# Hot-table lookups moved from three bf16 parts to two float32r parts and widened to six tables, with fills moved between engines and the last tiles' MLP stages reordered

A Trainium2 kernel in raw Bass, reviewed for correctness before it was run.

## The reference

~~~python
import numpy as np
import jax
import jax.numpy as jnp
def _softmax(x, axis=-1):
    return jax.nn.softmax(x, axis=axis)
def _gelu(x):
    return jax.nn.gelu(x, approximate=True)
def _silu(x):
    return jax.nn.silu(x)
def _sigmoid(x):
    return jax.nn.sigmoid(x)
def _layernorm(x, axis=-1, eps=1e-05):
    m = jnp.mean(x, axis=axis, keepdims=True)
    v = jnp.var(x, axis=axis, keepdims=True)
    return (x - m) / jnp.sqrt(v + eps)
def _scatter_add(tgt, idx, src, axis=0):
    return tgt.at[idx].add(src)
def _segment_sum(src, seg, n):
    return jax.ops.segment_sum(src, seg, n)
kernel_name = 'mk_dlrm_tower_d1_rec_r8_c60c62'
def setup_inputs(seed: int=0):
    np.random.seed(seed)
    _w = jnp.asarray
    def _rec_inputs():
        import jax
        import jax.numpy as jnp
        _tk = jax.random.key(seed)
        ids = jnp.stack([jax.random.randint(jax.random.fold_in(_tk, 200 + f), (512,), 0, v, jnp.int32) for f, v in enumerate([1250, 1250, 1000, 1000, 1250, 12500, 1250, 1000, 1250, 12500, 1250, 1000, 1250, 12500, 1000, 12500, 12500, 125000, 12500, 1250, 12500, 1250, 1250, 1250, 1000, 1000])], axis=1)
        tbl_0 = 0.05 * jax.random.normal(jax.random.fold_in(_tk, 500 + 0), (1250, 128), jnp.float32)
        tbl_1 = 0.05 * jax.random.normal(jax.random.fold_in(_tk, 500 + 1), (1250, 128), jnp.float32)
        tbl_2 = 0.05 * jax.random.normal(jax.random.fold_in(_tk, 500 + 2), (1000, 128), jnp.float32)
        tbl_3 = 0.05 * jax.random.normal(jax.random.fold_in(_tk, 500 + 3), (1000, 128), jnp.float32)
        tbl_4 = 0.05 * jax.random.normal(jax.random.fold_in(_tk, 500 + 4), (1250, 128), jnp.float32)
        tbl_5 = 0.05 * jax.random.normal(jax.random.fold_in(_tk, 500 + 5), (12500, 128), jnp.float32)
        tbl_6 = 0.05 * jax.random.normal(jax.random.fold_in(_tk, 500 + 6), (1250, 128), jnp.float32)
        tbl_7 = 0.05 * jax.random.normal(jax.random.fold_in(_tk, 500 + 7), (1000, 128), jnp.float32)
        tbl_8 = 0.05 * jax.random.normal(jax.random.fold_in(_tk, 500 + 8), (1250, 128), jnp.float32)
        tbl_9 = 0.05 * jax.random.normal(jax.random.fold_in(_tk, 500 + 9), (12500, 128), jnp.float32)
        tbl_10 = 0.05 * jax.random.normal(jax.random.fold_in(_tk, 500 + 10), (1250, 128), jnp.float32)
        tbl_11 = 0.05 * jax.random.normal(jax.random.fold_in(_tk, 500 + 11), (1000, 128), jnp.float32)
        tbl_12 = 0.05 * jax.random.normal(jax.random.fold_in(_tk, 500 + 12), (1250, 128), jnp.float32)
        tbl_13 = 0.05 * jax.random.normal(jax.random.fold_in(_tk, 500 + 13), (12500, 128), jnp.float32)
        tbl_14 = 0.05 * jax.random.normal(jax.random.fold_in(_tk, 500 + 14), (1000, 128), jnp.float32)
        tbl_15 = 0.05 * jax.random.normal(jax.random.fold_in(_tk, 500 + 15), (12500, 128), jnp.float32)
        tbl_16 = 0.05 * jax.random.normal(jax.random.fold_in(_tk, 500 + 16), (12500, 128), jnp.float32)
        tbl_17 = 0.05 * jax.random.normal(jax.random.fold_in(_tk, 500 + 17), (125000, 128), jnp.float32)
        tbl_18 = 0.05 * jax.random.normal(jax.random.fold_in(_tk, 500 + 18), (12500, 128), jnp.float32)
        tbl_19 = 0.05 * jax.random.normal(jax.random.fold_in(_tk, 500 + 19), (1250, 128), jnp.float32)
        tbl_20 = 0.05 * jax.random.normal(jax.random.fold_in(_tk, 500 + 20), (12500, 128), jnp.float32)
        tbl_21 = 0.05 * jax.random.normal(jax.random.fold_in(_tk, 500 + 21), (1250, 128), jnp.float32)
        tbl_22 = 0.05 * jax.random.normal(jax.random.fold_in(_tk, 500 + 22), (1250, 128), jnp.float32)
        tbl_23 = 0.05 * jax.random.normal(jax.random.fold_in(_tk, 500 + 23), (1250, 128), jnp.float32)
        tbl_24 = 0.05 * jax.random.normal(jax.random.fold_in(_tk, 500 + 24), (1000, 128), jnp.float32)
        tbl_25 = 0.05 * jax.random.normal(jax.random.fold_in(_tk, 500 + 25), (1000, 128), jnp.float32)
        _rk = jax.random.fold_in(_tk, 7)
        r_dense_features = -0.000520686 + 1.00062 * jax.random.normal(jax.random.fold_in(_rk, 101), (512, 128), jnp.float32)
        W_top1 = 0.0405887 * jax.random.normal(jax.random.fold_in(_tk, 801), (607, 512), jnp.float32)
        W_top2 = 0.0441942 * jax.random.normal(jax.random.fold_in(_tk, 802), (512, 256), jnp.float32)
        W_top3 = 0.0625 * jax.random.normal(jax.random.fold_in(_tk, 803), (256, 1), jnp.float32)
        b_top1 = jnp.zeros((512,), jnp.float32)
        b_top2 = jnp.zeros((256,), jnp.float32)
        return (r_dense_features, ids, tbl_0, tbl_1, tbl_2, tbl_3, tbl_4, tbl_5, tbl_6, tbl_7, tbl_8, tbl_9, tbl_10, tbl_11, tbl_12, tbl_13, tbl_14, tbl_15, tbl_16, tbl_17, tbl_18, tbl_19, tbl_20, tbl_21, tbl_22, tbl_23, tbl_24, tbl_25, W_top1, b_top1, W_top2, b_top2, W_top3)
    r_dense_features, ids, tbl_0, tbl_1, tbl_2, tbl_3, tbl_4, tbl_5, tbl_6, tbl_7, tbl_8, tbl_9, tbl_10, tbl_11, tbl_12, tbl_13, tbl_14, tbl_15, tbl_16, tbl_17, tbl_18, tbl_19, tbl_20, tbl_21, tbl_22, tbl_23, tbl_24, tbl_25, W_top1, b_top1, W_top2, b_top2, W_top3 = _rec_inputs()
    def _L0_rec_setup():
        import jax, jax.numpy as jnp
        import numpy as np
        B, F, D = (2048, 26, 128)
        key = jax.random.key(seed)
        k1, k2 = jax.random.split(key)
        dense_features = jax.random.normal(k1, (B, D), dtype=jnp.float32)
        sparse_values = jax.random.normal(k2, (B, F, D), dtype=jnp.float32)
        return {'dense_features': dense_features, 'sparse_values': sparse_values}
    _L0_rec_all = _L0_rec_setup()
    _L0_rec_in = {k: v for k, v in _L0_rec_all.items() if k in ()}
    del _L0_rec_all
    return {'r_dense_features': r_dense_features, 'ids': ids, 'tbl_0': tbl_0, 'tbl_1': tbl_1, 'tbl_2': tbl_2, 'tbl_3': tbl_3, 'tbl_4': tbl_4, 'tbl_5': tbl_5, 'tbl_6': tbl_6, 'tbl_7': tbl_7, 'tbl_8': tbl_8, 'tbl_9': tbl_9, 'tbl_10': tbl_10, 'tbl_11': tbl_11, 'tbl_12': tbl_12, 'tbl_13': tbl_13, 'tbl_14': tbl_14, 'tbl_15': tbl_15, 'tbl_16': tbl_16, 'tbl_17': tbl_17, 'tbl_18': tbl_18, 'tbl_19': tbl_19, 'tbl_20': tbl_20, 'tbl_21': tbl_21, 'tbl_22': tbl_22, 'tbl_23': tbl_23, 'tbl_24': tbl_24, 'tbl_25': tbl_25, 'W_top1': W_top1, 'b_top1': b_top1, 'W_top2': W_top2, 'b_top2': b_top2, 'W_top3': W_top3}
def reference(r_dense_features, ids, tbl_0, tbl_1, tbl_2, tbl_3, tbl_4, tbl_5, tbl_6, tbl_7, tbl_8, tbl_9, tbl_10, tbl_11, tbl_12, tbl_13, tbl_14, tbl_15, tbl_16, tbl_17, tbl_18, tbl_19, tbl_20, tbl_21, tbl_22, tbl_23, tbl_24, tbl_25, W_top1, b_top1, W_top2, b_top2, W_top3):
    import jax
    import jax.numpy as jnp
    def _L0_rec_ref(dense_features, sparse_values):
        import jax, jax.numpy as jnp
        import numpy as np
        B, F, D = (2048, 26, 128)
        sd = jnp.einsum('bfd,bd->bf', sparse_values, dense_features)
        ss = jnp.einsum('bfd,bgd->bfg', sparse_values, sparse_values)
        iu, ju = jnp.triu_indices(F, k=1)
        pairs = ss[:, iu, ju]
        return jnp.concatenate([dense_features, sd, pairs], axis=1)
    e = jnp.stack([tbl_0[ids[:, 0]], tbl_1[ids[:, 1]], tbl_2[ids[:, 2]], tbl_3[ids[:, 3]], tbl_4[ids[:, 4]], tbl_5[ids[:, 5]], tbl_6[ids[:, 6]], tbl_7[ids[:, 7]], tbl_8[ids[:, 8]], tbl_9[ids[:, 9]], tbl_10[ids[:, 10]], tbl_11[ids[:, 11]], tbl_12[ids[:, 12]], tbl_13[ids[:, 13]], tbl_14[ids[:, 14]], tbl_15[ids[:, 15]], tbl_16[ids[:, 16]], tbl_17[ids[:, 17]], tbl_18[ids[:, 18]], tbl_19[ids[:, 19]], tbl_20[ids[:, 20]], tbl_21[ids[:, 21]], tbl_22[ids[:, 22]], tbl_23[ids[:, 23]], tbl_24[ids[:, 24]], tbl_25[ids[:, 25]]], axis=1)
    z = _L0_rec_ref(r_dense_features, e)
    z = z.reshape(z.shape[0], -1)
    h = jnp.concatenate([z, r_dense_features], axis=1)
    h = jnp.maximum(h @ W_top1 + b_top1, 0.0)
    h = jnp.maximum(h @ W_top2 + b_top2, 0.0)
    y = h @ W_top3
    return y
_drawn_inputs = setup_inputs
def setup_inputs(seed=0):
    import zlib
    import numpy as np
    out = dict(_drawn_inputs(seed))
    spreads = {'b_top1': (0.0, 0.1), 'b_top2': (0.0, 0.1)}
    factors = {}
    for name, (base, spread) in spreads.items():
        noise = np.random.default_rng([zlib.crc32(name.encode()), seed]).standard_normal(out[name].shape)
        drawn = base * np.exp(spread * noise) if base else spread * noise
        out[name] = jnp.asarray(drawn.astype(out[name].dtype))
    for name, factor in factors.items():
        out[name] = (out[name] * factor).astype(out[name].dtype)
    return out
~~~

## The kernel before

This version passed the check below.

~~~python
def dlrm_tower(nc, r_dense_features, ids, ids_cols, tables, W_top1, b_top1, W_top2, b_top2, W_top3, out):
    import concourse.bass as bass
    from concourse import mybir
    from contextlib import ExitStack
    fp32 = mybir.dt.float32
    i32 = mybir.dt.int32
    fp16 = mybir.dt.float16
    bf16 = mybir.dt.bfloat16
    ALU = mybir.AluOpType
    ACT = mybir.ActivationFunctionType
    P = 128
    B, F = ids.shape
    D = tables[0].shape[1]
    H1, H2 = W_top2.shape
    NT = B // P
    QUAD = 32
    SPG = P // QUAD
    NV = F + 1
    DENSE = F
    GPT = P // SPG
    GPB = 8
    NG = GPT // GPB
    NC = -(-F // SPG)
    N1 = H1 // P
    N2 = H2 // P
    M = QUAD * (SPG - 1) + NV
    ONE = NV
    HOT = [25, 24, 14, 11]
    HC = 8
    HP = tables[HOT[0]].shape[0] // HC
    assert all(tables[f].shape[0] == HP * HC <= 2048 for f in HOT) and HP <= P
    HS = HP // 16 * 16
    NH = len(HOT)
    SLOTS = [[21, 22, 23, DENSE], [17, 18, 19, 20], [12, 13, 15, 16], [8, 9, 10], [4, 5, 6, 7], [0, 1, 2, 3]]
    NQ = len(SLOTS)
    assert sorted(sum(SLOTS, HOT)) == list(range(NV))
    def runs(q):
        found = []
        for at, slot in enumerate(SLOTS[q]):
            if found and found[-1][1] + found[-1][2] == slot:
                found[-1][2] += 1
            else:
                found.append([at, slot, 1])
        return found
    def width(j):
        return len(range(j, F, SPG))
    with ExitStack() as ctx:
        def sb(name, shape, dt=fp32):
            return ctx.enter_context(nc.sbuf_tensor(name, shape, dt))
        def ps(name, shape):
            return ctx.enter_context(nc.psum_tensor(name, shape, fp32))
        def sem(name):
            return ctx.enter_context(nc.semaphore(name))
        ids_sb = sb("ids_sb", [P, NT, F], i32)
        dense = sb("dense", [P, NT, D])
        emb = sb("emb", [P, 2, F, D])
        vecT = sb("vecT", [P, B, QUAD])
        pairs = sb("pairs", [P, NC, B])
        w1_pair = sb("w1_pair", [P, NC, H1])
        w1_dense = sb("w1_dense", [P, 2, H1])
        w1_sum = sb("w1_sum", [P, H1])
        w2 = sb("w2", [P, N1, H2])
        w3 = sb("w3", [P, N2])
        b2 = sb("b2", [P, N2])
        h1T = sb("h1T", [P, N1, B])
        h2T = sb("h2T", [P, N2, B])
        y = sb("y", [1, P, NT])
        ident = sb("ident", [P, P])
        row_int = sb("row_int", [HP, HC], i32)
        row_of = sb("row_of", [HP, HC])
        hot_ids = sb("hot_ids", [P, 2, B], i32)
        hot_idh = sb("hot_idh", [HP, 2, B], fp16)
        one_hot = sb("one_hot", [HP, 2, HC, B], bf16)
        hot_tab = sb("hot_tab", [HP, 2, HC, D])
        hot_rest = sb("hot_rest", [HP, HC, D])
        hot_part = sb("hot_part", [HP, 2, 3, HC, D], bf16)
        tp = [ps(f"tp{i}", [P, 4, P]) for i in range(2)]
        gram = [ps(f"gram{i}", [P, GPB, P]) for i in range(2)]
        mlp1 = ps("mlp1", [P, N1, P])
        mlp2 = ps("mlp2", [P, 4, P])
        ids_in = sem("ids_in")
        dense_in = sem("dense_in")
        gathered = [[sem(f"gathered{t}_{q}") for q in range(NQ)] for t in range(NT)]
        hot_ids_in = [sem(f"hot_ids_in{k}") for k in range(NH)]
        hot_tab_in = [sem(f"hot_tab_in{k}") for k in range(NH)]
        rows_int = sem("rows_int")
        rows_set = sem("rows_set")
        idh_set = sem("idh_set")
        one_hot_set = sem("one_hot_set")
        high_set = sem("high_set")
        rest_set = sem("rest_set")
        mid_set = sem("mid_set")
        low_set = sem("low_set")
        hot_done = sem("hot_done")
        hot_set = sem("hot_set")
        w1_in = sem("w1_in")
        wd_in = sem("wd_in")
        w23_in = sem("w23_in")
        w1_zero = sem("w1_zero")
        pads_set = sem("pads_set")
        ident_zero = sem("ident_zero")
        ident_set = sem("ident_set")
        wsum_set = sem("wsum_set")
        transposed = sem("transposed")
        vec_set = sem("vec_set")
        gram_done = sem("gram_done")
        pairs_act = sem("pairs_act")
        pairs_dve = sem("pairs_dve")
        mlp1_done = sem("mlp1_done")
        h1_act = sem("h1_act")
        h1_dve = sem("h1_dve")
        mlp2_done = sem("mlp2_done")
        h2_set = sem("h2_set")
        mlp3_done = sem("mlp3_done")
        y_set = sem("y_set")
        y_out = sem("y_out")
        block = ctx.enter_context(nc.Block())
        @block.sync
        def _(sp):
            sp.dma_start(ids_sb[:], ids.rearrange("(p t) f -> p t f", t=NT)).then_inc(ids_in, 16)
            def load_hot(k):
                table = tables[HOT[k]].rearrange("(p c) d -> p c d", c=HC)
                if k >= 2:
                    sp.wait_ge(idh_set, k - 1)
                col = ids_cols[HOT[k]:HOT[k] + 1, :]
                sp.dma_start(hot_ids[:, k % 2, :], col.to_broadcast([P, B])).then_inc(hot_ids_in[k], 16)
                if k >= 2:
                    sp.wait_ge(rest_set, k - 1)
                sp.dma_start(hot_tab[0:HS, k % 2], table[0:HS]).then_inc(hot_tab_in[k], 16)
                sp.dma_start(hot_tab[HS:HP, k % 2], table[HS:HP]).then_inc(hot_tab_in[k], 16)
            load_hot(0)
            load_hot(1)
            sp.dma_start(dense[:], r_dense_features.rearrange("(p t) d -> p t d", t=NT)).then_inc(dense_in, 16)
            sp.dma_start(w1_dense[:, 0], W_top1[0:D, :]).then_inc(wd_in, 16)
            sp.dma_start(w1_dense[:, 1], W_top1[W_top1.shape[0] - D:, :]).then_inc(wd_in, 16)
            for k in range(2, NH):
                load_hot(k)
            sp.wait_ge(w1_zero, 1)
            row = D + F
            for i in range(F):
                j, c = i % SPG, i // SPG
                if i < F - 1:
                    n = F - 1 - i
                    sp.dma_start(w1_pair[QUAD * j + i + 1:QUAD * j + F, c, :],
                                 W_top1[row:row + n, :]).then_inc(w1_in, 16)
                    row += n
            for j in range(SPG):
                n = width(j)
                sp.dma_start(w1_pair[QUAD * j + DENSE:QUAD * j + DENSE + 1, 0:n, :],
                             W_top1[D + j:D + j + SPG * (n - 1) + 1:SPG, :].rearrange("(o c) n -> o c n", o=1)
                             ).then_inc(w1_in, 16)
            sp.dma_start(w1_pair[ONE:ONE + 1, 0, :], b_top1.rearrange("(o n) -> o n", o=1)).then_inc(w1_in, 16)
            sp.dma_start(w2[:], W_top2.rearrange("(k p) n -> p k n", p=P)).then_inc(w23_in, 16)
            with nc.allow_non_contiguous_dma(reason="two short columns"):
                sp.dma_start(w3[:], W_top3.rearrange("(k p) o -> p (k o)", p=P)).then_inc(w23_in, 16)
                sp.dma_start(b2[:], b_top2.rearrange("(k p) -> p k", p=P)).then_inc(w23_in, 16)
            sp.wait_ge(y_set, NT)
            sp.dma_start(out.rearrange("(o b) n -> o (b n)", o=1), y[:].rearrange("o p t -> o (p t)")).then_inc(y_out, 16)
            sp.wait_ge(y_out, 16)
        W1_LOADS = (F - 1) + SPG + 1
        @block.gpsimd
        def _(pool):
            nc.gpsimd.memset(ident[:], 0.0).then_inc(ident_zero, 1)
            pool.wait_ge(ident_zero, 1)
            nc.gpsimd.affine_select(out=ident[:], in_=ident[:], compare_op=ALU.not_equal, fill=1.0,
                                    base=0, pattern=[[-1, P]], channel_multiplier=1).then_inc(ident_set, 1)
            nc.gpsimd.iota(row_int[:], [[1, HC]], base=0, channel_multiplier=HC).then_inc(rows_int, 1)
            pool.wait_ge(ids_in, 16)
            for t in range(NT):
                for q, slots in enumerate(SLOTS):
                    if t >= 2:
                        pool.wait_ge(transposed, (t - 2) * NQ + q + 1)
                    for f in slots:
                        if f == DENSE:
                            continue
                        nc.gpsimd.indirect_dma_start(emb[:, t % 2, f, :], None, tables[f],
                                                     bass.IndirectOffsetOnAxis(ids_sb[:, t, f:f + 1], 0)
                                                     ).then_inc(gathered[t][q], 16)
        def hot_psum(k):
            return gram[k // 2 % 2][:, 4 * (k % 2):4 * (k % 2) + 4, :]
        def h1_psum(t, half):
            return (tp[0][:, 0:2] if t == NT - 1 and half else mlp1[:, 2 * half:2 * half + 2])
        def h2_psum(t, k):
            return (tp[1][:, 0] if t == NT - 1 and k else mlp2[:, k])
        def pair_copy(engine, t, g, s, j):
            n = width(j)
            src = gram[(t * NG + g) % 2][QUAD * s:QUAD * s + NV, :, s * F + j:s * F + j + SPG * (n - 1) + 1:SPG]
            b0 = t * P + g * GPB * SPG + s
            dst = pairs[QUAD * j:QUAD * j + NV, 0:n, b0:b0 + SPG * (GPB - 1) + 1:SPG].rearrange("p c g -> p g c")
            return engine(dst, src)
        @block.scalar
        def _(act):
            def split_hot(k):
                act.wait_ge(hot_tab_in[k], 32)
                if k >= 2:
                    act.wait_ge(hot_done, k - 1)
                nc.scalar.copy(hot_part[:, k % 2, 0], hot_tab[:, k % 2]).then_inc(high_set, 1)
                act.wait_ge(rest_set, k + 1)
                nc.scalar.copy(hot_part[:, k % 2, 1], hot_rest[:]).then_inc(mid_set, 1)
            def hot_out(k):
                act.wait_ge(hot_done, k + 1)
                nc.scalar.copy(vecT[:, :, HOT[k]], hot_psum(k).rearrange("d t p -> d (t p)")).then_inc(hot_set, 1)
            def slots_out(t, q):
                act.wait_ge(transposed, t * NQ + q + 1)
                for at, slot, n in runs(q):
                    last = nc.scalar.copy(vecT[:, t * P:(t + 1) * P, slot:slot + n].rearrange("p b s -> p s b"),
                                          tp[(t * NQ + q) % 2][:, at:at + n, :])
                last.then_inc(vec_set, 1)
            def pairs_out(t, g):
                act.wait_ge(gram_done, t * NG + g + 1)
                for s in range(2):
                    for j in range(SPG):
                        last = pair_copy(nc.scalar.copy, t, g, s, j)
                last.then_inc(pairs_act, 1)
            def h2_out(t, k):
                act.wait_ge(mlp2_done, N2 * t + k + 1)
                act.wait_ge(w23_in, 48)
                nc.scalar.activation(h2T[:, k, t * P:(t + 1) * P], h2_psum(t, k), ACT.Relu,
                                     bias=b2[:, k:k + 1]).then_inc(h2_set, 1)
            split_hot(0)
            split_hot(1)
            slots_out(0, 0)
            hot_out(0)
            split_hot(2)
            slots_out(0, 1)
            hot_out(1)
            split_hot(3)
            slots_out(0, 2)
            slots_out(0, 3)
            hot_out(2)
            slots_out(0, 4)
            hot_out(3)
            slots_out(0, 5)
            act.wait_ge(pads_set, 2)
            for t in range(1, NT):
                slots_out(t, 0)
                pairs_out(t - 1, 0)
                pairs_out(t - 1, 1)
                slots_out(t, 1)
                pairs_out(t - 1, 2)
                pairs_out(t - 1, 3)
                slots_out(t, 2)
                slots_out(t, 3)
                for k in range(N2):
                    h2_out(t - 1, k)
                slots_out(t, 4)
                slots_out(t, 5)
            for g in range(NG):
                pairs_out(NT - 1, g)
            act.wait_ge(mlp1_done, 2 * NT - 1)
            nc.scalar.activation(h1T[:, 0:2, (NT - 1) * P:], h1_psum(NT - 1, 0), ACT.Relu).then_inc(h1_act, 1)
            for k in range(N2):
                h2_out(NT - 1, k)
        @block.vector
        def _(dve):
            dve.wait_ge(rows_int, 1)
            nc.vector.tensor_copy(row_of[:], row_int[:]).then_inc(rows_set, 1)
            dve.wait_ge(rows_set, 1)
            def make_one_hot(k):
                dve.wait_ge(hot_ids_in[k], 16)
                nc.vector.tensor_copy(hot_idh[:, k % 2], hot_ids[0:HP, k % 2]).then_inc(idh_set, 1)
                dve.wait_ge(idh_set, k + 1)
                if k >= 2:
                    dve.wait_ge(hot_done, k - 1)
                for c in range(HC):
                    last = nc.vector.tensor_scalar(one_hot[:, k % 2, c], hot_idh[:, k % 2],
                                                   row_of[:, c:c + 1], None, ALU.is_equal)
                last.then_inc(one_hot_set, 1)
            def split_rest(k):
                if k > 0:
                    dve.wait_ge(low_set, k)
                dve.wait_ge(high_set, k + 1)
                nc.vector.tensor_tensor(hot_rest[:], hot_tab[:, k % 2], hot_part[:, k % 2, 0],
                                        ALU.subtract).then_inc(rest_set, 1)
            def split_low(k):
                dve.wait_ge(mid_set, k + 1)
                nc.vector.tensor_tensor(hot_part[:, k % 2, 2], hot_rest[:], hot_part[:, k % 2, 1],
                                        ALU.subtract).then_inc(low_set, 1)
            split_rest(0)
            make_one_hot(0)
            split_low(0)
            split_rest(1)
            make_one_hot(1)
            split_low(1)
            nc.vector.memset(w1_pair[:], 0.0).then_inc(w1_zero, 1)
            split_rest(2)
            make_one_hot(2)
            split_low(2)
            nc.vector.memset(vecT[:, :, NV:QUAD], 0.0).then_inc(pads_set, 1)
            split_rest(3)
            make_one_hot(3)
            split_low(3)
            nc.vector.memset(pairs[:], 1.0).then_inc(pads_set, 1)
            dve.wait_ge(wd_in, 32)
            nc.vector.tensor_tensor(w1_sum[:], w1_dense[:, 0], w1_dense[:, 1], ALU.add).then_inc(wsum_set, 1)
            dve.wait_ge(pads_set, 2)
            for t in range(NT):
                for g in range(NG):
                    dve.wait_ge(gram_done, t * NG + g + 1)
                    for s in range(2, SPG):
                        for j in range(SPG):
                            last = pair_copy(nc.vector.tensor_copy, t, g, s, j)
                    last.then_inc(pairs_dve, 1)
                dve.wait_ge(mlp1_done, 2 * (t + 1))
                for half in range(2):
                    if half == 1 or t < NT - 1:
                        last = nc.vector.tensor_scalar_max(h1T[:, 2 * half:2 * half + 2, t * P:(t + 1) * P],
                                                           h1_psum(t, half), 0.0)
                last.then_inc(h1_dve, 1)
                dve.wait_ge(mlp3_done, t + 1)
                nc.vector.tensor_copy(y[:, :, t], mlp2[0:1, N2, :]).then_inc(y_set, 1)
        @block.tensor
        def _(pe):
            def transposes(t, q):
                k = t * NQ + q
                if k >= 2:
                    pe.wait_ge(vec_set, k - 1)
                pe.wait_ge(gathered[t][q], 16 * sum(slot != DENSE for slot in SLOTS[q]))
                for at, slot in enumerate(SLOTS[q]):
                    src = dense[:, t, :] if slot == DENSE else emb[:, t % 2, slot, :]
                    last = nc.tensor.transpose(tp[k % 2][:, at, :], src, ident[:])
                last.then_inc(transposed, 1)
            def look_up(k):
                pe.wait_ge(one_hot_set, k + 1)
                pe.wait_ge(low_set, k + 1)
                if k >= 4:
                    pe.wait_ge(hot_set, k - 3)
                steps = [(part, c) for part in range(3) for c in range(HC)]
                for part, c in steps:
                    last = nc.tensor.matmul(hot_psum(k), hot_part[:, k % 2, part, c, :], one_hot[:, k % 2, c],
                                            start=(part, c) == steps[0], stop=(part, c) == steps[-1])
                last.then_inc(hot_done, 1)
            def grams(t, g):
                k = t * NG + g
                pe.wait_ge(vec_set, NQ * (t + 1))
                if k == 0:
                    pe.wait_ge(hot_set, NH)
                    pe.wait_ge(pads_set, 1)
                if k >= 2:
                    pe.wait_ge(pairs_act, k - 1)
                    pe.wait_ge(pairs_dve, k - 1)
                for i in range(GPB):
                    b0 = t * P + (g * GPB + i) * SPG
                    last = nc.tensor.matmul(gram[k % 2][0:M, i, 0:SPG * F],
                                            vecT[:, b0:b0 + SPG, :].rearrange("p b s -> p (b s)")[:, 0:M],
                                            vecT[:, b0:b0 + SPG, 0:F], start=True, stop=True)
                last.then_inc(gram_done, 1)
            def layer1_dense(t):
                cols = slice(t * P, (t + 1) * P)
                if t > 0:
                    pe.wait_ge(h1_dve, t)
                else:
                    pe.wait_ge(wsum_set, 1)
                for n in range(N1):
                    fresh = n == 0 or (t == NT - 1 and n == 2)
                    if fresh and n == 2:
                        pe.wait_ge(vec_set, NQ * NT)
                    nc.tensor.matmul(h1_psum(t, n // 2)[:, n % 2], w1_sum[:, n * P:(n + 1) * P],
                                     vecT[:, cols, DENSE], start=fresh, stop=False, skip_group_check=True)
            def layer1_pairs(t, half):
                if t == 0:
                    pe.wait_ge(w1_in, 16 * W1_LOADS)
                pe.wait_ge(pairs_act, NG * (t + 1))
                pe.wait_ge(pairs_dve, NG * (t + 1))
                cols = slice(t * P, (t + 1) * P)
                for n in (2 * half, 2 * half + 1):
                    for c in range(NC):
                        rows = QUAD * min(SPG, F - c * SPG)
                        last = nc.tensor.matmul(h1_psum(t, half)[:, n % 2], w1_pair[0:rows, c, n * P:(n + 1) * P],
                                                pairs[0:rows, c, cols], start=False, stop=c == NC - 1,
                                                skip_group_check=True)
                last.then_inc(mlp1_done, 1)
            def layer2(t):
                cols = slice(t * P, (t + 1) * P)
                if t > 0:
                    pe.wait_ge(y_set, t)
                else:
                    pe.wait_ge(w23_in, 48)
                if t == NT - 1:
                    pe.wait_ge(h1_act, 1)
                else:
                    pe.wait_ge(h1_dve, t + 1)
                for n in range(N2):
                    for k in range(N1):
                        if t == NT - 1 and (n, k) == (0, 2):
                            pe.wait_ge(h1_dve, NT)
                        last = nc.tensor.matmul(h2_psum(t, n), w2[:, k, n * P:(n + 1) * P], h1T[:, k, cols],
                                                start=k == 0, stop=k == N1 - 1)
                        if k == N1 - 1:
                            if t == NT - 1:
                                last.then_inc(mlp2_done, 1)
                            elif n == N2 - 1:
                                last.then_inc(mlp2_done, N2)
            def layer3(t):
                cols = slice(t * P, (t + 1) * P)
                for k in range(N2):
                    pe.wait_ge(h2_set, N2 * t + (k + 1 if t == NT - 1 else N2))
                    last = nc.tensor.matmul(mlp2[0:1, N2, :], w3[:, k:k + 1], h2T[:, k, cols],
                                            start=k == 0, stop=k == N2 - 1)
                last.then_inc(mlp3_done, 1)
            pe.wait_ge(ident_set, 1)
            pe.wait_ge(dense_in, 16)
            look_up(0)
            transposes(0, 0)
            look_up(1)
            transposes(0, 1)
            look_up(2)
            transposes(0, 2)
            transposes(0, 3)
            look_up(3)
            transposes(0, 4)
            transposes(0, 5)
            for t in range(1, NT):
                transposes(t, 0)
                grams(t - 1, 0)
                grams(t - 1, 1)
                transposes(t, 1)
                grams(t - 1, 2)
                grams(t - 1, 3)
                layer1_dense(t - 1)
                transposes(t, 2)
                layer1_pairs(t - 1, 0)
                layer1_pairs(t - 1, 1)
                transposes(t, 3)
                layer2(t - 1)
                transposes(t, 4)
                layer3(t - 1)
                transposes(t, 5)
            for g in range(NG):
                grams(NT - 1, g)
            layer1_dense(NT - 1)
            layer1_pairs(NT - 1, 0)
            layer1_pairs(NT - 1, 1)
            layer2(NT - 1)
            layer3(NT - 1)
def kernel(**inputs):
    import numpy as np
    import concourse.bacc as bacc
    from concourse import mybir
    from concourse.bass_utils import run_bass_kernel_spmd
    nc = bacc.Bacc("TRN2", target_bir_lowering=False, num_devices=1)
    arrays, aps = {}, {}
    for name, value in inputs.items():
        a = np.ascontiguousarray(value)
        arrays[f"in_{name}"] = a
        aps[name] = nc.dram_tensor(f"in_{name}", a.shape, mybir.dt.from_np(a.dtype), kind="ExternalInput").ap()
    batch, features = inputs["ids"].shape
    cols = np.ascontiguousarray(np.asarray(inputs["ids"]).reshape(128, batch // 128, features)
                                .transpose(2, 1, 0).reshape(features, batch))
    arrays["in_ids_cols"] = cols
    ids_cols = nc.dram_tensor("in_ids_cols", cols.shape, mybir.dt.from_np(cols.dtype), kind="ExternalInput").ap()
    out = nc.dram_tensor("out_y", (batch, 1), mybir.dt.float32, kind="ExternalOutput").ap()
    dlrm_tower(nc, aps["r_dense_features"], aps["ids"], ids_cols, [aps[f"tbl_{f}"] for f in range(features)],
               aps["W_top1"], aps["b_top1"], aps["W_top2"], aps["b_top2"], aps["W_top3"], out)
    return run_bass_kernel_spmd(nc, [arrays], core_ids=[0]).results[0]["out_y"]
~~~

## The change

The change answers two more 1000-row tables with one-hot matmuls instead of indirect gathers. It splits each hot table into a high and a low float32r part, so a lookup takes 16 matmuls instead of 24 and drops one copy, one subtraction and a staging buffer. The constant fills of `vecT` and `pairs` move from VectorE to ScalarE. Layers 2 and 3 of the tiles are placed later in each engine's stream so that TensorE does not wait on the MLP chain.

~~~diff
--- before.py
+++ after.py
@@ -4,9 +4,9 @@
     from contextlib import ExitStack
     fp32 = mybir.dt.float32
     i32 = mybir.dt.int32
     fp16 = mybir.dt.float16
-    bf16 = mybir.dt.bfloat16
+    fp32r = mybir.dt.float32r
     ALU = mybir.AluOpType
     ACT = mybir.ActivationFunctionType
     P = 128
     B, F = ids.shape
@@ -24,15 +24,15 @@
     N1 = H1 // P
     N2 = H2 // P
     M = QUAD * (SPG - 1) + NV
     ONE = NV
-    HOT = [25, 24, 14, 11]
+    HOT = [25, 24, 14, 11, 7, 3]
     HC = 8
     HP = tables[HOT[0]].shape[0] // HC
     assert all(tables[f].shape[0] == HP * HC <= 2048 for f in HOT) and HP <= P
     HS = HP // 16 * 16
     NH = len(HOT)
-    SLOTS = [[21, 22, 23, DENSE], [17, 18, 19, 20], [12, 13, 15, 16], [8, 9, 10], [4, 5, 6, 7], [0, 1, 2, 3]]
+    SLOTS = [[21, 22, 23, DENSE], [17, 18, 19, 20], [12, 13, 15, 16], [8, 9, 10], [4, 5, 6], [0, 1, 2]]
     NQ = len(SLOTS)
     assert sorted(sum(SLOTS, HOT)) == list(range(NV))
     def runs(q):
         found = []
@@ -69,12 +69,12 @@
         row_int = sb("row_int", [HP, HC], i32)
         row_of = sb("row_of", [HP, HC])
         hot_ids = sb("hot_ids", [P, 2, B], i32)
         hot_idh = sb("hot_idh", [HP, 2, B], fp16)
-        one_hot = sb("one_hot", [HP, 2, HC, B], bf16)
+        one_hot = sb("one_hot", [HP, 2, HC, B], fp32r)
         hot_tab = sb("hot_tab", [HP, 2, HC, D])
-        hot_rest = sb("hot_rest", [HP, HC, D])
-        hot_part = sb("hot_part", [HP, 2, 3, HC, D], bf16)
+        hot_part = sb("hot_part", [HP, 2, 2, HC, D], fp32r)
+        filling = sb("filling", [P, 2])
         tp = [ps(f"tp{i}", [P, 4, P]) for i in range(2)]
         gram = [ps(f"gram{i}", [P, GPB, P]) for i in range(2)]
         mlp1 = ps("mlp1", [P, N1, P])
         mlp2 = ps("mlp2", [P, 4, P])
@@ -87,10 +87,9 @@
         rows_set = sem("rows_set")
         idh_set = sem("idh_set")
         one_hot_set = sem("one_hot_set")
         high_set = sem("high_set")
-        rest_set = sem("rest_set")
-        mid_set = sem("mid_set")
+        filling_set = sem("filling_set")
         low_set = sem("low_set")
         hot_done = sem("hot_done")
         hot_set = sem("hot_set")
         w1_in = sem("w1_in")
@@ -124,9 +123,9 @@
                     sp.wait_ge(idh_set, k - 1)
                 col = ids_cols[HOT[k]:HOT[k] + 1, :]
                 sp.dma_start(hot_ids[:, k % 2, :], col.to_broadcast([P, B])).then_inc(hot_ids_in[k], 16)
                 if k >= 2:
-                    sp.wait_ge(rest_set, k - 1)
+                    sp.wait_ge(low_set, k - 1)
                 sp.dma_start(hot_tab[0:HS, k % 2], table[0:HS]).then_inc(hot_tab_in[k], 16)
                 sp.dma_start(hot_tab[HS:HP, k % 2], table[HS:HP]).then_inc(hot_tab_in[k], 16)
             load_hot(0)
             load_hot(1)
@@ -189,15 +188,13 @@
             dst = pairs[QUAD * j:QUAD * j + NV, 0:n, b0:b0 + SPG * (GPB - 1) + 1:SPG].rearrange("p c g -> p g c")
             return engine(dst, src)
         @block.scalar
         def _(act):
-            def split_hot(k):
+            def split_high(k):
                 act.wait_ge(hot_tab_in[k], 32)
                 if k >= 2:
                     act.wait_ge(hot_done, k - 1)
                 nc.scalar.copy(hot_part[:, k % 2, 0], hot_tab[:, k % 2]).then_inc(high_set, 1)
-                act.wait_ge(rest_set, k + 1)
-                nc.scalar.copy(hot_part[:, k % 2, 1], hot_rest[:]).then_inc(mid_set, 1)
             def hot_out(k):
                 act.wait_ge(hot_done, k + 1)
                 nc.scalar.copy(vecT[:, :, HOT[k]], hot_psum(k).rearrange("d t p -> d (t p)")).then_inc(hot_set, 1)
             def slots_out(t, q):
@@ -216,21 +213,28 @@
                 act.wait_ge(mlp2_done, N2 * t + k + 1)
                 act.wait_ge(w23_in, 48)
                 nc.scalar.activation(h2T[:, k, t * P:(t + 1) * P], h2_psum(t, k), ACT.Relu,
                                      bias=b2[:, k:k + 1]).then_inc(h2_set, 1)
-            split_hot(0)
-            split_hot(1)
+            act.wait_ge(filling_set, 2)
+            nc.scalar.copy(vecT[:, :, NV:QUAD], filling[:, 0:1].to_broadcast([P, B, QUAD - NV])).then_inc(pads_set, 1)
+            split_high(0)
+            split_high(1)
+            hot_out(0)
+            split_high(2)
             slots_out(0, 0)
-            hot_out(0)
-            split_hot(2)
+            hot_out(1)
+            split_high(3)
             slots_out(0, 1)
-            hot_out(1)
-            split_hot(3)
+            hot_out(2)
+            split_high(4)
             slots_out(0, 2)
+            hot_out(3)
+            split_high(5)
             slots_out(0, 3)
-            hot_out(2)
+            nc.scalar.copy(pairs[:], filling[:, 1:2].to_broadcast([P, NC, B])).then_inc(pads_set, 1)
+            hot_out(4)
             slots_out(0, 4)
-            hot_out(3)
+            hot_out(5)
             slots_out(0, 5)
             act.wait_ge(pads_set, 2)
             for t in range(1, NT):
                 slots_out(t, 0)
@@ -240,20 +244,27 @@
                 pairs_out(t - 1, 2)
                 pairs_out(t - 1, 3)
                 slots_out(t, 2)
                 slots_out(t, 3)
-                for k in range(N2):
-                    h2_out(t - 1, k)
                 slots_out(t, 4)
+                if t < NT - 1:
+                    for k in range(N2):
+                        h2_out(t - 1, k)
                 slots_out(t, 5)
             for g in range(NG):
                 pairs_out(NT - 1, g)
+                if g == 0:
+                    for k in range(N2):
+                        h2_out(NT - 2, k)
             act.wait_ge(mlp1_done, 2 * NT - 1)
             nc.scalar.activation(h1T[:, 0:2, (NT - 1) * P:], h1_psum(NT - 1, 0), ACT.Relu).then_inc(h1_act, 1)
             for k in range(N2):
                 h2_out(NT - 1, k)
         @block.vector
         def _(dve):
+            nc.vector.memset(filling[:, 0:1], 0.0).then_inc(filling_set, 1)
+            nc.vector.memset(filling[:, 1:2], 1.0).then_inc(filling_set, 1)
+            nc.vector.memset(w1_pair[:], 0.0).then_inc(w1_zero, 1)
             dve.wait_ge(rows_int, 1)
             nc.vector.tensor_copy(row_of[:], row_int[:]).then_inc(rows_set, 1)
             dve.wait_ge(rows_set, 1)
             def make_one_hot(k):
@@ -265,69 +276,64 @@
                 for c in range(HC):
                     last = nc.vector.tensor_scalar(one_hot[:, k % 2, c], hot_idh[:, k % 2],
                                                    row_of[:, c:c + 1], None, ALU.is_equal)
                 last.then_inc(one_hot_set, 1)
-            def split_rest(k):
-                if k > 0:
-                    dve.wait_ge(low_set, k)
+            def split_low(k):
                 dve.wait_ge(high_set, k + 1)
-                nc.vector.tensor_tensor(hot_rest[:], hot_tab[:, k % 2], hot_part[:, k % 2, 0],
-                                        ALU.subtract).then_inc(rest_set, 1)
-            def split_low(k):
-                dve.wait_ge(mid_set, k + 1)
-                nc.vector.tensor_tensor(hot_part[:, k % 2, 2], hot_rest[:], hot_part[:, k % 2, 1],
+                nc.vector.tensor_tensor(hot_part[:, k % 2, 1], hot_tab[:, k % 2], hot_part[:, k % 2, 0],
                                         ALU.subtract).then_inc(low_set, 1)
-            split_rest(0)
-            make_one_hot(0)
-            split_low(0)
-            split_rest(1)
-            make_one_hot(1)
-            split_low(1)
-            nc.vector.memset(w1_pair[:], 0.0).then_inc(w1_zero, 1)
-            split_rest(2)
-            make_one_hot(2)
-            split_low(2)
-            nc.vector.memset(vecT[:, :, NV:QUAD], 0.0).then_inc(pads_set, 1)
-            split_rest(3)
-            make_one_hot(3)
-            split_low(3)
-            nc.vector.memset(pairs[:], 1.0).then_inc(pads_set, 1)
+            for k in range(NH):
+                make_one_hot(k)
+                split_low(k)
             dve.wait_ge(wd_in, 32)
             nc.vector.tensor_tensor(w1_sum[:], w1_dense[:, 0], w1_dense[:, 1], ALU.add).then_inc(wsum_set, 1)
             dve.wait_ge(pads_set, 2)
-            for t in range(NT):
-                for g in range(NG):
-                    dve.wait_ge(gram_done, t * NG + g + 1)
-                    for s in range(2, SPG):
-                        for j in range(SPG):
-                            last = pair_copy(nc.vector.tensor_copy, t, g, s, j)
-                    last.then_inc(pairs_dve, 1)
+            def pairs_out(t, g):
+                dve.wait_ge(gram_done, t * NG + g + 1)
+                for s in range(2, SPG):
+                    for j in range(SPG):
+                        last = pair_copy(nc.vector.tensor_copy, t, g, s, j)
+                last.then_inc(pairs_dve, 1)
+            def h1_out(t):
                 dve.wait_ge(mlp1_done, 2 * (t + 1))
                 for half in range(2):
                     if half == 1 or t < NT - 1:
                         last = nc.vector.tensor_scalar_max(h1T[:, 2 * half:2 * half + 2, t * P:(t + 1) * P],
                                                            h1_psum(t, half), 0.0)
                 last.then_inc(h1_dve, 1)
+            def y_out_of(t):
                 dve.wait_ge(mlp3_done, t + 1)
                 nc.vector.tensor_copy(y[:, :, t], mlp2[0:1, N2, :]).then_inc(y_set, 1)
+            for t in range(NT):
+                for g in range(NG):
+                    pairs_out(t, g)
+                if t == NT - 1:
+                    y_out_of(t - 1)
+                h1_out(t)
+                if t != NT - 2:
+                    y_out_of(t)
         @block.tensor
         def _(pe):
             def transposes(t, q):
                 k = t * NQ + q
                 if k >= 2:
                     pe.wait_ge(vec_set, k - 1)
                 pe.wait_ge(gathered[t][q], 16 * sum(slot != DENSE for slot in SLOTS[q]))
                 for at, slot in enumerate(SLOTS[q]):
+                    if slot == DENSE and t == 0:
+                        pe.wait_ge(dense_in, 16)
                     src = dense[:, t, :] if slot == DENSE else emb[:, t % 2, slot, :]
                     last = nc.tensor.transpose(tp[k % 2][:, at, :], src, ident[:])
                 last.then_inc(transposed, 1)
             def look_up(k):
                 pe.wait_ge(one_hot_set, k + 1)
-                pe.wait_ge(low_set, k + 1)
+                pe.wait_ge(high_set, k + 1)
                 if k >= 4:
                     pe.wait_ge(hot_set, k - 3)
-                steps = [(part, c) for part in range(3) for c in range(HC)]
+                steps = [(part, c) for part in range(2) for c in range(HC)]
                 for part, c in steps:
+                    if (part, c) == (1, 0):
+                        pe.wait_ge(low_set, k + 1)
                     last = nc.tensor.matmul(hot_psum(k), hot_part[:, k % 2, part, c, :], one_hot[:, k % 2, c],
                                             start=(part, c) == steps[0], stop=(part, c) == steps[-1])
                 last.then_inc(hot_done, 1)
             def grams(t, g):
@@ -398,17 +404,18 @@
                     last = nc.tensor.matmul(mlp2[0:1, N2, :], w3[:, k:k + 1], h2T[:, k, cols],
                                             start=k == 0, stop=k == N2 - 1)
                 last.then_inc(mlp3_done, 1)
             pe.wait_ge(ident_set, 1)
-            pe.wait_ge(dense_in, 16)
             look_up(0)
+            look_up(1)
             transposes(0, 0)
-            look_up(1)
+            look_up(2)
             transposes(0, 1)
-            look_up(2)
+            look_up(3)
             transposes(0, 2)
+            look_up(4)
             transposes(0, 3)
-            look_up(3)
+            look_up(5)
             transposes(0, 4)
             transposes(0, 5)
             for t in range(1, NT):
                 transposes(t, 0)
@@ -421,15 +428,20 @@
                 transposes(t, 2)
                 layer1_pairs(t - 1, 0)
                 layer1_pairs(t - 1, 1)
                 transposes(t, 3)
-                layer2(t - 1)
                 transposes(t, 4)
-                layer3(t - 1)
+                if t < NT - 1:
+                    layer2(t - 1)
                 transposes(t, 5)
+                if t < NT - 1:
+                    layer3(t - 1)
             for g in range(NG):
                 grams(NT - 1, g)
+                if g == 0:
+                    layer2(NT - 2)
             layer1_dense(NT - 1)
+            layer3(NT - 2)
             layer1_pairs(NT - 1, 0)
             layer1_pairs(NT - 1, 1)
             layer2(NT - 1)
             layer3(NT - 1)
~~~

## The check

The check is the build for the chip, then a run in the instruction-level simulator with its race detector on. The run must end, and the outputs must be finite and agree with the reference within bounds. The ways it can end:

A. it passes
B. a data race: two accesses to the same memory (SBUF, PSUM or DRAM) that nothing orders, a PSUM bank conflict among them
C. a semaphore race: a wait that different increments can meet, or an increment or clear that is not ordered with a wait and can change what the wait sees
D. deadlock or hang: instructions wait on each other for ever, whether the build finds the cycle, the simulator stops, or the run times out
E. NaN or inf turns up in an output or on the way
F. wrong values: finite, but they differ from the reference by more than the check allows
G. a read of memory that was never written or still holds another tile's data, or an access out of bounds
H. the build refuses the kernel: no space, an operand or instruction that the hardware rules do not allow, or a check of the builder such as low-precision accumulation
I. the chip stops the program with an error

## The review, before the run

Sizes: B=512, NT=4, NQ=6, NG=4, N2=2, NH=6, HP=125.

**SBUF space.** `one_hot` grows from 16384 to 32768 bytes per partition. `hot_part` grows from 12288 to 16384, and `hot_rest` (4096) goes. Summing every `sb(...)` gives 211960 bytes. The Trainium skill (SBUF page) gives about 208 KiB usable, or 212992. That leaves 1032 bytes for padding and constants, which is tight but fits.

**Operand rules.** Both lookup operands are float32r, and each is written as float32r by its producer (`nc.scalar.copy`, `tensor_scalar`, `tensor_tensor`). The matmul is K=125, M=128, N=512 into exactly one bank. The fills use `filling[:, 0:1].to_broadcast([P, B, QUAD - NV])`, which takes a rank-2 pattern to rank 3. The only other use, `col.to_broadcast([P, B])`, keeps the rank. Nothing shown settles whether the builder accepts this, so it deserves the least trust.

**Hot buffers, reuse at k and k-2.**
- `hot_tab`: SP waits `low_set >= k-1`. `split_low(k-2)` itself waited on `high_set`, so both readers are done.
- `hot_part` part 0: ACT waits `hot_done >= k-1`. `look_up(k-2)` waited on `low_set >= k-1` before part 1, so DVE's read is covered too.
- `hot_part` part 1 and `one_hot`: DVE waits `hot_done >= k-1` in `make_one_hot(k)`.
- `hot_ids`: SP waits `idh_set >= k-1`.
- `hot_idh`: the copy at k overwrites what the compares of k-2 read, on one engine. The wait `idh_set >= k` inside `make_one_hot(k-1)` lies between them, on an increment issued after those compares. Ordered.

**PSUM for lookups.** `hot_psum(4)` and `hot_psum(5)` return to the banks of 0 and 1. `pe.wait_ge(hot_set, k - 3)` asks for 1 and 2, which is right. Grams wait for `hot_set >= 6`.

**Fills.** `filling_set` reaches 2 before ACT reads. ACT fills `vecT` pads first and `pairs` second, so PE's `pads_set >= 1` still means the pads. ACT and DVE both wait for 2 before copying pairs.

**Startup progress.**
- `look_up(2)` needs `split_high(2)`, which sits behind `hot_out(0)` only.
- `look_up(3)` needs `slots_out(0,0)` and `hot_out(1)`.
- `look_up(4)` needs `slots_out(0,1)` and `hot_out(2)`.
- `look_up(5)` needs `slots_out(0,2)` and `hot_out(3)`.
- In each case PE has already issued the transpose and lookup required. `dense` is queued on SP before the first waiting `load_hot(2)`, so `dense_in` cannot be blocked.

**Steady loop.** For t=1 and 2, PE runs `transposes(t,4)`, `layer2`, `transposes(t,5)`, `layer3`. ACT runs `slots_out(t,4)`, `h2_out`, `slots_out(t,5)`. The orders agree.

**Tail.**
- `layer2(2)` needs `y_set >= 2` and `h1_dve >= 3`. Both are met because DVE skips `y_out_of(2)` after `h1_out(2)`.
- `mlp2_done` becomes 6, which meets `h2_out(2,k)`'s 5 and 6. ACT reaches it after `pairs_out(3,0)`, which needs only `grams(3,0)`.
- `grams(3,3)` needs `pairs_act >= 14`, behind that `h2_out`. PE has already issued `layer2(2)`.
- `layer3(2)` needs `h2_set >= 6`. DVE then runs `y_out_of(2)` before `h1_out(3)`, and `layer2(3)` waits `y_set >= 3`.
- `y_set` ends at 4, as SP expects.

**Bank conflicts.** `layer3(2)` writes the `mlp2` bank only after both ACT reads. DVE's read of `mlp2` overlaps PE writes to `mlp1` and `tp[0]` only. The reuse of `tp[0]` and `tp[1]` is covered by `vec_set >= 24`. `layer3(2)`'s start flag cannot clear the open `mlp1` and `tp[0]` groups, since the Trainium skill (PSUM page) confines the clear to the written bank.

**Indices.** Tables 3 and 7 have 1000 rows. `SLOTS` and `HOT` together cover 0 to 26. Gather counts follow the shortened lists.

**Numerics.** Ids below 1000 are exact in fp16 and the one-hot values are exact. High plus low recovers most of the fp32 mantissa. Even a single rounded part should leave only a small relative error.

Chances: A 75%, B 5%, C 1%, D 2%, E 1%, F 3%, G 1%, H 11%, I 1%.

Forecast: A.

## The result

The version passed the check.

## Which parts matter

Each of these was run through the same check:

- the change without its part at lines 244 to 256 (from `for k in range(N2):`) of the kernel before: deadlocked ("DeadlockException: Deadlock detected! / simulate(): machine quiescent with 53 timeline(s) still parked — deadlock: /   core 0 I-250: parked on SemWait { wait: SyncWait { sync_type: semaphore, id: 155, ant_name: Some("transposed"), wait_mode: sem_ge_imm, wait_value: Some(1), wait_reg: None }, receive_overhead_ns: 8 }")

## Why

The version passed, so each hazard below was ordered in that run. The slips described are not run unless marked otherwise.

**The constant fills.** ScalarE's first instruction is `act.wait_ge(filling_set, 2)`. The only two increments are the `filling` memsets that now open the vector block, which wait for nothing.

The one run with a part left out bears on this. Lines 244 to 256 of the kernel before reach down to `dve.wait_ge(rows_int, 1)`. Leaving that part out therefore removes the three new memsets, along with the move of `h2_out`.

- ScalarE then parks at its first wait, ahead of `split_high(0)`, so `high_set` stays at 0.
- TensorE parks in `look_up(0)` at `pe.wait_ge(high_set, k + 1)`. That stands before `transposes(0, 0)` in its stream, so `transposed` stays at 0.
- The gather loop on GpSimd asks for `(t - 2) * NQ + q + 1`, which is 1 at t=2, q=0. The printed wait on "transposed" with value 1 fits that.

A hang in the tail would leave `transposed` well above 1, so the message points to start-up.

**Order of ScalarE and TensorE in the last tile.** TensorE runs `transposes(3, 5)`, `grams(3, 0)`, then `layer2(2)`. ScalarE runs `slots_out(3, 4)`, `slots_out(3, 5)`, `pairs_out(3, 0)`, then `h2_out(2, k)`.

Each `layer2` before the last adds 2 to `mlp2_done`, so `layer2(2)` brings it to 6. The waits ask for 5 and 6.

Had `h2_out(2, 0)` stayed ahead of `slots_out(3, 4)`, ScalarE would wait for `layer2(2)`. TensorE would wait in `grams(3, 0)`, which precedes `layer2(2)`, for `vec_set` 24, and the last two of those increments stand behind `h2_out`. The left-out run contains this cycle as well but stops before reaching it.

**VectorE in the tail.** `if t != NT - 2:` delays `y_out_of(2)` until after the four `pairs_out(3, g)`. `layer3(2)` comes after all the grams, and `grams(3, 2)` is k=14 and needs `pairs_dve` 13. Copying `y` straight after `h1_out(2)` would wait for `layer3(2)` while the grams waited for VectorE.

**Reuse of the hot buffers.** `sp.wait_ge(low_set, k - 1)` guards `hot_tab`. `split_low` is its last reader and starts only after `high_set`, so ScalarE's read is over too. A wait on `high_set` there would let the DMA overwrite rows that VectorE still subtracts.

Part 0 of `hot_part` has two readers, TensorE and VectorE. ScalarE's wait on `hot_done` covers both, because `look_up` waits for `low_set` before its second half.

**PSUM with six lookups.** `hot_psum(4)` and `hot_psum(5)` take the banks of lookups 0 and 1. `pe.wait_ge(hot_set, k - 3)` asks for 1 and 2, which are the copies out of those banks. Those copies are also ordered through `high_set`, because `split_high(4)` and `split_high(5)` stand behind them in ScalarE's stream and `look_up` waits for 5 and 6 there.

**Space.** The `sb(...)` tensors total 211960 bytes per partition. The Trainium skill's SBUF page gives about 208 KiB usable, 212992 bytes. Keeping the 4096 bytes of `hot_rest` would exceed that.

**Numerics.** The low part is the table minus the high part as stored, so what the first copy rounds away goes into the second, up to the second's own float32r rounding.

No run leaves out the `filling` memsets without the `h2_out` move, so telling them apart rests on the value in the printed wait. The `w1_zero` memset was left out as well; the data loader sits earlier, at `low_set`, so it was not what stopped first. Only one of 53 parked timelines is printed, and no timing is shown.

## On a chip

The pass leaves open how closely a chip's float32r matmuls reproduce the two-part lookup, since the values checked come from the simulator's own arithmetic. Nothing shown states the precision of float32r products on the chip; that the second part holds what the first lost rests on the code.

## The review in hindsight

The forecast was right. What decided it was walking the engines' streams side by side, as in "ACT reaches it after `pairs_out(3,0)`, which needs only `grams(3,0)`", together with the counts of 5 and 6 on `mlp2_done`. The fills were closed by "`filling_set` reaches 2 before ACT reads", and the left-out run agrees that ScalarE cannot start without that.

One reason was attached to the wrong place: "Both are met because DVE skips `y_out_of(2)` after `h1_out(2)`." `layer2(2)` needs `y_set` 2 and `h1_dve` 3, and both are reached before the skip matters. The skip lets VectorE go on to `pairs_out(3, 0)`, which `grams(3, 2)` needs through `pairs_dve`.

The place trusted least, a broadcast from rank 2 to rank 3, turned out to be accepted.

## What to carry to other kernels

When work moves to another engine, list the first wait of every stream and name the instruction that satisfies it. The run without the opening memsets hung with `transposed` still short of 1, on a semaphore well downstream of the missing one. So read a deadlock message by the value waited for, and walk back from there to a wait whose increment is missing, or to a wait already met on the walk, which closes a cycle.
